# A change to a kernel

A Trainium2 kernel in raw Bass. Each change is traced through the code before it is run; then its result is given, and at the end why.

## The inputs

From the reference program:

~~~python
kernel_name = 'mk_cond_resid_d1_seqx_r2_73e926'
_drawn_inputs = setup_inputs
def setup_inputs(seed: int=0):
    np.random.seed(seed)
    _w = jnp.asarray
    def _rec_inputs():
        import jax
        import jax.numpy as jnp
        _rk = jax.random.key(seed)
        x = 0.0001044 + 1 * jax.random.normal(jax.random.fold_in(_rk, 1), (16, 512, 512), jnp.float32)
        _lenS = 512 - jax.random.randint(jax.random.fold_in(_rk, 7), (16,), 0, max(1, 512 // 4) + 1, jnp.int32)
        _lenS2 = 512 - jax.random.randint(jax.random.fold_in(_rk, 8), (16,), 0, max(1, 512 // 4) + 1, jnp.int32)
        cond_1024 = 0.00141218 + 0.997886 * jax.random.normal(jax.random.fold_in(_rk, 11), (16, 512), jnp.float32)
        return (x, cond_1024)
    x, cond_1024 = _rec_inputs()
    def _L0_cond_setup():
        import jax, jax.numpy as jnp
        import numpy as np
        B, T, C = (64, 256, 512)
        key = jax.random.key(seed)
        ks = jax.random.split(key, 17)
        s_in = 1.0 / np.sqrt(C)
        def lin(kw, kb, fan_in):
            s = 1.0 / np.sqrt(fan_in)
            W = jax.random.uniform(kw, (C, fan_in), jnp.float32, -s, s)
            b = jax.random.uniform(kb, (C,), jnp.float32, -s, s)
            return (W, b)
        Wxz, bxz = lin(ks[0], ks[1], C)
        Whz, bhz = lin(ks[2], ks[3], C)
        Wxr, bxr = lin(ks[4], ks[5], C)
        Whr, bhr = lin(ks[6], ks[7], C)
        Wxh, bxh = lin(ks[8], ks[9], C)
        Whh, bhh = lin(ks[10], ks[11], C)
        Whq, bhq = lin(ks[12], ks[13], C)
        X = jax.random.normal(ks[14], (B, T, C), jnp.float32)
        h0 = jax.random.normal(ks[15], (B, C), jnp.float32)
        return {'X': X, 'h0': h0, 'Wxz': Wxz, 'bxz': bxz, 'Whz': Whz, 'bhz': bhz, 'Wxr': Wxr, 'bxr': bxr, 'Whr': Whr, 'bhr': bhr, 'Wxh': Wxh, 'bxh': bxh, 'Whh': Whh, 'bhh': bhh, 'Whq': Whq, 'bhq': bhq}
    _L0_cond_all = _L0_cond_setup()
    _L0_cond_in = {k: v for k, v in _L0_cond_all.items() if k in ('Wxz', 'bxz', 'Whz', 'bhz', 'Wxr', 'bxr', 'Whr', 'bhr', 'Wxh', 'bxh', 'Whh', 'bhh', 'Whq', 'bhq')}
    del _L0_cond_all
    return {'x': x, 'cond_1024': cond_1024, 'L0_cond_Wxz': _L0_cond_in['Wxz'], 'L0_cond_bxz': _L0_cond_in['bxz'], 'L0_cond_Whz': _L0_cond_in['Whz'], 'L0_cond_bhz': _L0_cond_in['bhz'], 'L0_cond_Wxr': _L0_cond_in['Wxr'], 'L0_cond_bxr': _L0_cond_in['bxr'], 'L0_cond_Whr': _L0_cond_in['Whr'], 'L0_cond_bhr': _L0_cond_in['bhr'], 'L0_cond_Wxh': _L0_cond_in['Wxh'], 'L0_cond_bxh': _L0_cond_in['bxh'], 'L0_cond_Whh': _L0_cond_in['Whh'], 'L0_cond_bhh': _L0_cond_in['bhh'], 'L0_cond_Whq': _L0_cond_in['Whq'], 'L0_cond_bhq': _L0_cond_in['bhq']}
def setup_inputs(seed=0):
    import zlib
    import numpy as np
    out = dict(_drawn_inputs(seed))
    spreads = {}
    factors = {'cond_1024': 3.353,
     'L0_cond_bxz': 22.801,
     'L0_cond_Whz': 4.098,
     'L0_cond_bhz': 24.378,
     'L0_cond_Wxr': 8.0,
     'L0_cond_bxr': 200.0,
     'L0_cond_Whr': 8.0,
     'L0_cond_bhr': 200.0,
     'L0_cond_bxh': 4.701,
     'L0_cond_bhh': 4.614}
    for name, (base, spread) in spreads.items():
        noise = np.random.default_rng([zlib.crc32(name.encode()), seed]).standard_normal(out[name].shape)
        drawn = base * np.exp(spread * noise) if base else spread * noise
        out[name] = jnp.asarray(drawn.astype(out[name].dtype))
    for name, factor in factors.items():
        out[name] = (out[name] * factor).astype(out[name].dtype)
    return out
~~~

## The kernel

This version passes the check below.

~~~python
from contextlib import ExitStack
import concourse.bass as bass
from concourse import mybir
F32 = mybir.dt.float32
ALU = mybir.AluOpType
ACT = mybir.ActivationFunctionType
P = 128
G = 4
Q = 32
B = 16
C = G * P
R, Z, H = range(3)
PARTS = [(0, 1), (1, 2), (2, 4)]
N = len(PARTS)
def gru(nc, x_t, x_res, h0, w_x, w_h, w_q, b_gate, b_out, out):
    turns = x_t.shape[0]
    pairs = 2 * turns
    half = G // 2
    W = P + P // 2
    CW = G * W
    with ExitStack() as ctx:
        def sb(name, shape):
            return ctx.enter_context(nc.sbuf_tensor(name, shape, F32))
        def bank(name, banks=1):
            return ctx.enter_context(nc.psum_tensor(name, [P, 512 * banks], F32))
        def sem(name):
            return ctx.enter_context(nc.semaphore(name))
        wx = [sb(f"wx_{n}", [P, G, CW]) for n in "vu"]
        wh = [sb(f"wh{g}", [P, G, C]) for g in range(3)]
        wq = sb("wq", [P, G, C])
        w_sum = [sb(f"t{n}", [P, half, CW]) for n in range(1, 5)]
        bias_in = sb("bias_in", [P, 2, 2, W])
        bias_rows = sb("bias_rows", [P, 2, W])
        bias_out = sb("bias_out", [P, P])
        xr = sb("xr", [P, 2, G, Q])
        x_b1 = sb("x_b1", [P, half, Q])
        x_sum = {n: sb(f"s{n}", [P, half, Q]) for n in range(1, 5)}
        p16 = sb("p16", [P, W])
        p167 = sb("p167", [P, W])
        y_io = sb("y_io", [P, 2, P])
        states = sb("states", [P, 2, G, 3 * B])
        reset_state = sb("reset_state", [P, G, 2 * B])
        pre_t = [sb(f"pre_t{g}", [P, G, Q]) for g in range(3)]
        r_gate = sb("r_gate", [P, G, B])
        z_gate = sb("z_gate", [P, G, B])
        z_not = sb("z_not", [P, G, B])
        cand = sb("cand", [P, G, B])
        kept = sb("kept", [P, G, B])
        fresh = sb("fresh", [P, G, B])
        gates = [bank(f"gates{a}", 2) for a in range(2)]
        y_bank = bank("y_bank")
        p16_bank = bank("p16_bank")
        p5_bank = bank("p5_bank")
        p7_bank = bank("p7_bank")
        zeroed = sem("zeroed")
        wx_loaded = [sem("wv_loaded"), sem("wu_loaded")]
        wh_loaded = [sem(f"wh_loaded{g}") for g in range(3)]
        wq_loaded = sem("wq_loaded")
        t_ready = [sem(f"t{n}_ready") for n in range(1, 5)]
        bias_loaded = sem("bias_loaded")
        bias_ready = sem("bias_ready")
        h0_loaded = sem("h0_loaded")
        banks_primed = sem("banks_primed")
        u_filled = sem("u_filled")
        p5_filled = sem("p5_filled")
        y_filled = sem("y_filled")
        xr_loaded = sem("xr_loaded")
        xr_used = sem("xr_used")
        s1_ready = sem("s1_ready")
        s2_ready = sem("s2_ready")
        s4_ready = sem("s4_ready")
        s3_ready = sem("s3_ready")
        xb_loaded = sem("xb_loaded")
        xb_used = sem("xb_used")
        p1_done = sem("p1_done")
        p56_done = sem("p56_done")
        p7_done = sem("p7_done")
        p16_copied = sem("p16_copied")
        p167_ready = sem("p167_ready")
        va_put = sem("va_put")
        ua_put = sem("ua_put")
        vb_put = sem("vb_put")
        ub_put = sem("ub_put")
        y_loaded = [sem("y_loaded0"), sem("y_loaded1")]
        y_projected = sem("y_projected")
        y_added = sem("y_added")
        stored = [sem("stored0"), sem("stored1")]
        pre_done = [sem("r_pre_done"), sem("z_pre_done"), sem("h_pre_done")]
        r_turned = [sem(f"r_turned{h}") for h in range(N)]
        z_turned = sem("z_turned")
        h_turned = [sem(f"h_turned{h}") for h in range(N)]
        r_ready = [sem(f"r_ready{h}") for h in range(N)]
        z_ready = sem("z_ready")
        cand_ready = [sem(f"cand_ready{h}") for h in range(N)]
        reset_ready = [sem(f"reset_ready{h}") for h in range(N)]
        fresh_ready = [sem(f"fresh_ready{h}") for h in range(N)]
        state_ready = [sem(f"state_ready{h}") for h in range(N)]
        block = ctx.enter_context(nc.Block())
        Z_AT = 512 - P
        R_AT = (512, 512 + W)
        H_AT = 512 + P // 2
        def flat(t):
            return t.rearrange("p m b -> p (m b)")
        def v_cols(par):
            return gates[par][:, Z_AT:Z_AT + W]
        def u_cols(par):
            return gates[par][:, H_AT:H_AT + W]
        def gate_rows(g, par, rows):
            if g == R:
                return gates[par][rows, 512:512 + 2 * W].rearrange("p (a c) -> p a c", a=2)[:, :, 0:P // 2]
            at = Z_AT if g == Z else H_AT
            return gates[par][rows, at:at + P]
        def gate_part(g, par, a, b):
            at = R_AT[a // half] - (a // half) * (P // 2) if g == R else Z_AT if g == Z else H_AT
            return gates[par][:, at + Q * a:at + Q * b]
        def state_before(c):
            par, s = divmod(c, 2)
            return states[:, 1 - par, :, 2 * B:3 * B] if s == 0 else states[:, par, :, B:2 * B]
        def turn_loop(eng, turn):
            turn(0, first=True, last=False)
            with eng.Fori(1, turns - 1) as i:
                turn(i, first=False, last=False)
            turn(turns - 1, first=False, last=True)
        @block.sync
        def _(sp):
            def load_xr(n):
                sp.dma_start(xr[:], x_t[n]).then_inc(xr_loaded, 16)
            def load_xb(n):
                sp.dma_start(x_b1[:], x_t[n][:, 1, half:G]).then_inc(xb_loaded, 16)
            def load_res(k, par):
                sp.dma_start(y_io[:, par], x_res[k]).then_inc(y_loaded[par], 16)
            def store(k, par):
                sp.wait_ge(y_added, k + 1)
                sp.dma_start(out[k], y_io[:, par]).then_inc(stored[par], 16)
            def turn(i, first, last):
                if not last:
                    sp.wait_ge(xr_used, i + 1)
                    sp.wait_ge(s3_ready, i + 1)
                    load_xr(i + 1)
                for par in range(2):
                    if par == 1 and not last:
                        sp.wait_ge(xb_used, i + 1)
                        load_xb(i + 1)
                    if not first:
                        store(2 * i - 2 + par, par)
                        sp.wait_ge(stored[par], 16 * i)
                        load_res(2 * i + par, par)
            load_xr(0)
            sp.dma_start(wx[0][:], w_x[0]).then_inc(wx_loaded[0], 16)
            sp.dma_start(bias_in[:], b_gate).then_inc(bias_loaded, 16)
            sp.dma_start(wx[1][:], w_x[1]).then_inc(wx_loaded[1], 16)
            sp.wait_ge(zeroed, 2)
            sp.dma_start(states[:, 1, :, 2 * B:3 * B], h0).then_inc(h0_loaded, 16)
            for g in range(3):
                sp.dma_start(wh[g][:], w_h[g]).then_inc(wh_loaded[g], 16)
            load_xb(0)
            sp.dma_start(bias_out[:], b_out).then_inc(wq_loaded, 16)
            sp.dma_start(wq[:], w_q).then_inc(wq_loaded, 16)
            load_res(0, 0)
            load_res(1, 1)
            turn_loop(sp, turn)
            for par in range(2):
                store(pairs - 2 + par, par)
            for par in range(2):
                sp.wait_ge(stored[par], 16 * turns)
        @block.gpsimd
        def _(pool):
            def sum_1(n):
                pool.wait_ge(xr_loaded, 16 * (n + 1))
                nc.gpsimd.tensor_tensor(x_sum[1][:], xr[:, 1, 0:half], xr[:, 1, half:G], ALU.add).then_inc(s1_ready, 1)
            def sum_2(n):
                pool.wait_ge(s1_ready, n + 1)
                nc.gpsimd.tensor_tensor(x_sum[2][:], x_sum[1][:], xr[:, 0, 0:half], ALU.subtract).then_inc(s2_ready, 1)
            def sum_4(n):
                pool.wait_ge(s2_ready, n + 1)
                nc.gpsimd.tensor_tensor(x_sum[4][:], xr[:, 0, half:G], x_sum[2][:], ALU.subtract).then_inc(s4_ready, 1)
            def sum_3():
                nc.gpsimd.tensor_tensor(x_sum[3][:], xr[:, 0, 0:half], xr[:, 1, 0:half], ALU.subtract
                                        ).then_inc(s3_ready, 1)
            def turn(i, first, last):
                if not last:
                    pool.wait_ge(state_ready[N - 1], 4 * i + 2)
                    if first:
                        pool.wait_ge(p56_done, 1)
                    sum_1(i + 1)
                    pool.wait_ge(state_ready[N - 1], 4 * i + 3)
                    sum_2(i + 1)
                    sum_4(i + 1)
                    pool.wait_ge(state_ready[N - 1], 4 * i + 4)
                    sum_3()
            nc.gpsimd.memset(states[:], 0.0).then_inc(zeroed, 1)
            nc.gpsimd.memset(reset_state[:], 0.0).then_inc(zeroed, 1)
            sum_1(0)
            sum_2(0)
            sum_3()
            pool.wait_ge(wx_loaded[1], 16)
            nc.gpsimd.tensor_tensor(w_sum[2][:], wx[1][:, half:G], wx[1][:, 0:half], ALU.subtract
                                    ).then_inc(t_ready[2], 1)
            pool.wait_ge(t_ready[1], 1)
            nc.gpsimd.tensor_tensor(w_sum[3][:], wx[0][:, half:G], w_sum[1][:], ALU.subtract).then_inc(t_ready[3], 1)
            turn_loop(pool, turn)
        @block.tensor
        def _(pe):
            ALL, WIDE, NARROW = (0, W), (0, P), (P, W)
            def products(to, at, of, w, m, cols, start=False, stop=False):
                a, b = cols
                for j in range(G):
                    mm = nc.tensor.matmul(to[Q * j:Q * (j + 1), at + a:at + b], of[:, m, :], w[:, m, W * j + a:W * j + b],
                                          start=start, stop=stop, skip_group_check=True)
                return mm
            def project_y(k, par, first, end):
                if first == 0:
                    pe.wait_ge(y_filled, k + 1)
                for m in range(first, end):
                    for j in range(G):
                        mm = nc.tensor.matmul(y_bank[Q * j:Q * (j + 1), 0:P], states[:, par, m, B:3 * B],
                                              wq[:, m, P * j:P * (j + 1)], start=False, stop=(m == G - 1),
                                              skip_group_check=True)
                if end == G:
                    mm.then_inc(y_projected, 1)
            def recur(g, i, c, first=False):
                t = 4 * i + c
                par, s = divmod(c, 2)
                if first and c == 0:
                    pe.wait_ge(wh_loaded[g], 16)
                for m in range(G):
                    for h, (a, _) in enumerate(PARTS):
                        if m == a and g == R:
                            pe.wait_ge(state_ready[h], t + 1)
                        if m == a and g == H:
                            pe.wait_ge(reset_ready[h], t + 1)
                    if g == H:
                        of = reset_state[:, m, B:2 * B] if s == 0 else reset_state[:, m, :]
                    else:
                        of = state_before(c)[:, m] if s == 0 else states[:, par, m, 0:2 * B]
                    rows = B if s == 0 else 2 * B
                    for j in range(G):
                        w = wh[g][:, m, P * j:P * (j + 1)]
                        if g == R:
                            w = w.rearrange("p (a c) -> p a c", a=2)
                        mm = nc.tensor.matmul(gate_rows(g, par, slice(Q * j, Q * j + rows)), of, w, start=False,
                                              stop=(m == G - 1), skip_group_check=True)
                mm.then_inc(pre_done[g], 1)
            def p1(m, cols):
                return products(p16_bank, 0, xr[:, 0, 0:half], wx[0][:, 0:half], m, cols,
                                start=(m == 0 and cols[0] == 0), stop=(m == half - 1))
            def p6(m, cols):
                return products(p16_bank, 0, x_sum[2], w_sum[1], m, cols, stop=(m == half - 1))
            def p5(m):
                return products(p5_bank, 0, x_sum[1], w_sum[0], m, ALL, stop=(m == half - 1))
            def p7(m, cols):
                return products(p7_bank, 0, x_sum[3], w_sum[2], m, cols, start=(m == 0 and cols[0] == 0),
                                stop=(m == half - 1))
            def p2(m, cols):
                return products(gates[0], Z_AT, xr[:, 0, half:G], wx[0][:, half:G], m, cols)
            def p3(m):
                return products(gates[0], H_AT, x_sum[4], wx[1][:, half:G], m, ALL)
            def p4(m, cols):
                return products(gates[1], Z_AT, x_b1, w_sum[3], m, cols)
            def turn(i, first, last):
                recur(R, i, 0, first)
                recur(Z, i, 0, first)
                if not first:
                    pe.wait_ge(s3_ready, i + 1)
                    p7(0, WIDE)
                recur(H, i, 0, first)
                if first:
                    pe.wait_ge(s2_ready, 1)
                    pe.wait_ge(t_ready[1], 1)
                    for m in range(half):
                        p6(m, ALL)
                    pe.wait_ge(p5_filled, 1)
                    for m in range(half):
                        mm = p5(m)
                    mm.then_inc(p56_done, 1)
                    pe.wait_ge(s3_ready, 1)
                    pe.wait_ge(t_ready[2], 1)
                    p7(0, WIDE)
                p7(0, NARROW)
                p7(1, ALL).then_inc(p7_done, 1)
                if not first:
                    project_y(2 * i - 1, 1, 0, G)
                recur(R, i, 1)
                recur(Z, i, 1)
                if not last:
                    pe.wait_ge(xr_loaded, 16 * (i + 2))
                    if first:
                        pe.wait_ge(p16_copied, 1)
                    p1(0, WIDE)
                recur(H, i, 1)
                if not last:
                    p1(0, NARROW)
                    p1(1, ALL).then_inc(p1_done, 1)
                pe.wait_ge(xb_loaded, 16 * (i + 1))
                if first:
                    pe.wait_ge(t_ready[3], 1)
                pe.wait_ge(vb_put, i + 1)
                for m in range(half):
                    for cols in (WIDE, NARROW):
                        mm = p4(m, cols)
                mm.then_inc(xb_used, 1)
                if not last:
                    pe.wait_ge(s1_ready, i + 2)
                    pe.wait_ge(p5_filled, i + 2)
                    p5(0)
                recur(R, i, 2)
                recur(Z, i, 2)
                if not last:
                    pe.wait_ge(s2_ready, i + 2)
                    pe.wait_ge(va_put, i + 2)
                    p6(0, WIDE)
                recur(H, i, 2)
                if not last:
                    p6(0, NARROW)
                    p6(1, ALL)
                    p5(1).then_inc(p56_done, 1)
                if first:
                    pe.wait_ge(wq_loaded, 2 * 16)
                project_y(2 * i, 0, 0, G if last else G - 1)
                recur(R, i, 3)
                recur(Z, i, 3)
                if not last:
                    p2(0, WIDE)
                recur(H, i, 3)
                if not last:
                    project_y(2 * i, 0, G - 1, G)
                    pe.wait_ge(ua_put, i + 1)
                    p2(0, NARROW)
                    for cols in (WIDE, NARROW):
                        p2(1, cols)
                    pe.wait_ge(s4_ready, i + 1)
                    for m in range(half):
                        mm = p3(m)
                    mm.then_inc(xr_used, 1)
            pe.wait_ge(zeroed, 2)
            zeros = reset_state[:, 0, :], flat(reset_state[:])
            for j in range(G):
                rows = slice(Q * j, Q * (j + 1))
                for to, at in ((gates[0], Z_AT), (gates[0], 512), (gates[1], Z_AT), (gates[1], 512), (y_bank, 0), (p5_bank, 0)):
                    nc.tensor.matmul(to[rows, at:at + P], *zeros, start=True, stop=True)
                for to, at in ((gates[0], 512), (gates[1], 512), (p5_bank, 0)):
                    mm = nc.tensor.matmul(to[rows, at + P:at + 2 * P], *zeros, start=False, stop=True,
                                          skip_group_check=True)
            mm.then_inc(banks_primed, 1)
            pe.wait_ge(xr_loaded, 16)
            pe.wait_ge(wx_loaded[0], 16)
            for m in range(half):
                mm = p1(m, ALL)
            mm.then_inc(p1_done, 1)
            pe.wait_ge(va_put, 1)
            pe.wait_ge(u_filled, 1)
            for m in range(half):
                for cols in (WIDE, NARROW):
                    p2(m, cols)
            pe.wait_ge(wx_loaded[1], 16)
            for m in range(G):
                mm = products(gates[0], H_AT, xr[:, 0], wx[1], m, ALL)
            mm.then_inc(xr_used, 1)
            turn_loop(pe, turn)
            for h in range(N):
                pe.wait_ge(state_ready[h], 2 * pairs + 1)
            project_y(pairs - 1, 1, 0, G)
        @block.scalar
        def _(act):
            def fill_p5():
                nc.scalar.copy(p5_bank[:, 0:W], bias_rows[:, 1]).then_inc(p5_filled, 1)
            def fill_y(k):
                act.wait_ge(y_added, k)
                nc.scalar.copy(y_bank[:, 0:P], bias_out[:]).then_inc(y_filled, 1)
            def copy_p16(n):
                act.wait_ge(p56_done, n + 1)
                nc.scalar.copy(p16[:], p16_bank[:, 0:W]).then_inc(p16_copied, 1)
            def turn(i, first, last):
                for c in range(4):
                    t = 4 * i + c
                    mine = slice(B * (c % 2), B * (c % 2 + 1))
                    if c == 1 and first:
                        copy_p16(0)
                    elif c == 3 and not last:
                        copy_p16(i + 1)
                    for h, (a, b) in enumerate(PARTS):
                        act.wait_ge(r_turned[h], t + 1)
                        nc.scalar.activation(r_gate[:, a:b], pre_t[R][:, a:b, mine], ACT.Sigmoid
                                             ).then_inc(r_ready[h], 1)
                    act.wait_ge(z_turned, t + 1)
                    nc.scalar.activation(z_not[:], pre_t[Z][:, :, mine], ACT.Sigmoid, scale=-1.0)
                    nc.scalar.activation(z_gate[:], pre_t[Z][:, :, mine], ACT.Sigmoid).then_inc(z_ready, 1)
                    if c == 0 and not first:
                        fill_y(2 * i - 1)
                    elif c == 1 and not last:
                        act.wait_ge(ub_put, i + 1)
                        fill_p5()
                    elif c == 2 and first:
                        act.wait_ge(wq_loaded, 2 * 16)
                        nc.scalar.copy(y_bank[:, 0:P], bias_out[:]).then_inc(y_filled, 1)
                    elif c == 2:
                        fill_y(2 * i)
                    elif c == 3 and last:
                        fill_y(pairs - 1)
                    for h, (a, b) in enumerate(PARTS):
                        act.wait_ge(h_turned[h], t + 1)
                        nc.scalar.activation(cand[:, a:b], pre_t[H][:, a:b, mine], ACT.Tanh
                                             ).then_inc(cand_ready[h], 1)
            act.wait_ge(bias_ready, 1)
            act.wait_ge(banks_primed, 1)
            act.wait_ge(va_put, 1)
            nc.scalar.copy(u_cols(0), bias_rows[:, 1]).then_inc(u_filled, 1)
            fill_p5()
            turn_loop(act, turn)
        @block.vector
        def _(dve):
            def turn_pre(g, par, part, done):
                a, b = part
                nc.vector.transpose(flat(pre_t[g][:, a:b]), gate_part(g, par, a, b)).then_inc(done, 1)
            def add_y(k, par, loads):
                dve.wait_ge(y_loaded[par], 16 * loads)
                dve.wait_ge(y_projected, k + 1)
                nc.vector.tensor_tensor(y_io[:, par, :], y_bank[:, 0:P], y_io[:, par, :], ALU.add
                                        ).then_inc(y_added, 1)
            def put_va(n):
                dve.wait_ge(p1_done, n + 1)
                nc.vector.tensor_tensor(v_cols(0), p16_bank[:, 0:W], bias_rows[:, 0], ALU.add).then_inc(va_put, 1)
            def put_ua(n):
                dve.wait_ge(p16_copied, n + 1)
                nc.vector.tensor_tensor(u_cols(0), p16[:], p5_bank[:, 0:W], ALU.add).then_inc(ua_put, 1)
            def put_ub(n, first):
                if first:
                    dve.wait_ge(p16_copied, 1)
                dve.wait_ge(p7_done, n + 1)
                nc.vector.tensor_tensor(p167[:], p16[:], p7_bank[:, 0:W], ALU.add).then_inc(p167_ready, 1)
                dve.wait_ge(p167_ready, n + 1)
                nc.vector.tensor_tensor(u_cols(1), p167[:], p5_bank[:, 0:W], ALU.add).then_inc(ub_put, 1)
            def put_vb():
                nc.vector.tensor_tensor(v_cols(1), p167[:], bias_rows[:, 0], ALU.add).then_inc(vb_put, 1)
            def take_fresh(t, h):
                a, b = PARTS[h]
                dve.wait_ge(cand_ready[h], t + 1)
                nc.vector.tensor_tensor(fresh[:, a:b], z_not[:, a:b], cand[:, a:b], ALU.mult
                                        ).then_inc(fresh_ready[h], 1)
            def renew(t, h, new):
                a, b = PARTS[h]
                dve.wait_ge(fresh_ready[h], t + 1)
                nc.vector.tensor_tensor(new[:, a:b], fresh[:, a:b], kept[:, a:b], ALU.add
                                        ).then_inc(state_ready[h], 1)
            def turn(i, first, last):
                for c in range(4):
                    t = 4 * i + c
                    par, s = divmod(c, 2)
                    old, new = state_before(c), state_before((c + 1) % 4)
                    if c == 0 and not first:
                        add_y(2 * i - 2, 0, i)
                    elif c == 1:
                        put_ub(i, first)
                    elif c == 2:
                        if not last:
                            put_va(i + 1)
                        if not first:
                            add_y(2 * i - 1, 1, i)
                    elif c == 3 and not last:
                        put_ua(i + 1)
                    dve.wait_ge(pre_done[R], t + 1)
                    for h in range(N):
                        turn_pre(R, par, PARTS[h], r_turned[h])
                    for h, (a, b) in enumerate(PARTS):
                        dve.wait_ge(r_ready[h], t + 1)
                        nc.vector.tensor_tensor(reset_state[:, a:b, B:2 * B], r_gate[:, a:b], old[:, a:b], ALU.mult
                                                ).then_inc(reset_ready[h], 1)
                    dve.wait_ge(pre_done[Z], t + 1)
                    turn_pre(Z, par, (0, G), z_turned)
                    if c == 1:
                        put_vb()
                    elif c == 3 and last:
                        add_y(pairs - 2, 0, turns)
                    dve.wait_ge(z_ready, t + 1)
                    nc.vector.tensor_tensor(kept[:], z_gate[:], old, ALU.mult)
                    dve.wait_ge(pre_done[H], t + 1)
                    for h in range(N):
                        turn_pre(H, par, PARTS[h], h_turned[h])
                    take_fresh(t, 0)
                    take_fresh(t, 1)
                    renew(t, 0, new)
                    take_fresh(t, 2)
                    renew(t, 1, new)
                    renew(t, 2, new)
            dve.wait_ge(bias_loaded, 16)
            nc.vector.tensor_tensor(bias_rows[:], bias_in[:, 0], bias_in[:, 1], ALU.add).then_inc(bias_ready, 1)
            dve.wait_ge(bias_ready, 1)
            dve.wait_ge(banks_primed, 1)
            put_va(0)
            dve.wait_ge(wx_loaded[1], 16)
            nc.vector.tensor_tensor(w_sum[0][:], wx[1][:, 0:half], wx[0][:, 0:half], ALU.subtract
                                    ).then_inc(t_ready[0], 1)
            dve.wait_ge(t_ready[0], 1)
            nc.vector.tensor_tensor(w_sum[1][:], wx[1][:, half:G], w_sum[0][:], ALU.subtract).then_inc(t_ready[1], 1)
            dve.wait_ge(h0_loaded, 16)
            for h in range(N):
                dve.sem_inc(state_ready[h], 1)
            turn_loop(dve, turn)
            add_y(pairs - 1, 1, turns)
_W = "L0_cond_"
def kernel(**inputs):
    import numpy as _np
    import concourse.bacc as _bacc
    from concourse import mybir as _mybir
    from concourse.bass_utils import run_bass_kernel_spmd as _run
    x = _np.asarray(inputs["x"])
    batch, steps, chans = x.shape
    pairs = steps // 2
    def by_block(v):
        return v.reshape(*v.shape[:-1], G, Q, G).swapaxes(-1, -2).reshape(v.shape)
    def weight(name, blocked):
        w = _np.asarray(inputs[_W + name]).T.reshape(P, G, C)
        return by_block(w) if blocked else w
    def bias(name):
        return _np.asarray(inputs[_W + name])
    def in_vu(r, z, h):
        r, z, h = (v.reshape(*v.shape[:-1], G, P) for v in (r, z, h))
        return _np.concatenate([z, r[..., :P // 2], h, r[..., P // 2:]], axis=-1)
    def in_rows(v):
        return _np.repeat(v.reshape(G, -1), Q, axis=0)
    data = {
        "x_t": x.reshape(batch, pairs // 2, 2, 2, P, G).transpose(1, 4, 2, 5, 3, 0).reshape(pairs // 2, P, 2, G, Q),
        "x_res": x.reshape(batch, pairs, 2, G, P).transpose(1, 3, 2, 0, 4).reshape(pairs, P, P),
        "h0": _np.asarray(inputs["cond_1024"]).T.reshape(P, G, batch),
        "b_gate": _np.stack([in_rows(in_vu(*(by_block(bias(a + g)) for g in "rzh"))).reshape(P, 2, -1)
                             for a in ("bx", "bh")], axis=1),
        "b_out": in_rows(bias("bhq")),
        "w_q": weight("Whq", False),
    }
    vu = in_vu(*(weight("Wx" + g, True) for g in "rzh"))
    for n, part in zip("vu", _np.split(vu, 2, axis=-1)):
        data["w_x" + n] = part.reshape(P, G, -1)
    for g in "rzh":
        data["w_h" + g] = weight("Wh" + g, True)
    nc = _bacc.Bacc("TRN2", target_bir_lowering=False, num_devices=1)
    arrays, a = {}, {}
    for name, v in data.items():
        v = _np.ascontiguousarray(v)
        arrays[f"in_{name}"] = v
        a[name] = nc.dram_tensor(f"in_{name}", v.shape, _mybir.dt.from_np(v.dtype), kind="ExternalInput").ap()
    out = nc.dram_tensor("out", (pairs, P, P), _mybir.dt.float32, kind="ExternalOutput").ap()
    gru(nc, a["x_t"], a["x_res"], a["h0"], [a["w_x" + n] for n in "vu"], [a["w_h" + g] for g in "rzh"], a["w_q"],
        a["b_gate"], a["b_out"], out)
    r = _run(nc, [arrays], core_ids=[0])
    y = _np.asarray(r.results[0]["out"]).reshape(pairs, G, 2, batch, P)
    return _np.ascontiguousarray(y.transpose(3, 0, 2, 1, 4)).reshape(batch, steps, chans)
~~~

## The check

Each version is built for the chip and then run in the instruction-level simulator with its race detector on. The run must end, and the outputs must be finite and agree with the reference within bounds. A version can fail by a data race, a semaphore race, a deadlock, NaN or inf, wrong values, a read of memory that it has not written, or a refusal by the build. The simulator fills memory that was never written with NaN and refuses most reads of bytes that still belong to an earlier tile.

## Change 1, to the kernel above

~~~diff
--- before.py
+++ after.py
@@ -18,6 +18,7 @@
     half = G // 2
     W = P + P // 2
     CW = G * W
+    YW = P // 2
     with ExitStack() as ctx:
         def sb(name, shape):
             return ctx.enter_context(nc.sbuf_tensor(name, shape, F32))
@@ -37,6 +38,11 @@
         x_sum = {n: sb(f"s{n}", [P, half, Q]) for n in range(1, 5)}
         p16 = sb("p16", [P, W])
         p167 = sb("p167", [P, W])
+        wq_sum = [sb(f"yt{n}", [P, half, G * YW]) for n in range(1, 5)]
+        h_sum = {n: sb(f"ys{n}", [P, half, Q]) for n in range(1, 5)}
+        q16 = sb("q16", [P, YW])
+        q167 = sb("q167", [P, YW])
+        bias_q = sb("bias_q", [P, 3 * YW])
         y_io = sb("y_io", [P, 2, P])
         states = sb("states", [P, 2, G, 3 * B])
         reset_state = sb("reset_state", [P, G, 2 * B])
@@ -56,6 +62,7 @@
         wx_loaded = [sem("wv_loaded"), sem("wu_loaded")]
         wh_loaded = [sem(f"wh_loaded{g}") for g in range(3)]
         wq_loaded = sem("wq_loaded")
+        bias_out_loaded = sem("bias_out_loaded")
         t_ready = [sem(f"t{n}_ready") for n in range(1, 5)]
         bias_loaded = sem("bias_loaded")
         bias_ready = sem("bias_ready")
@@ -63,6 +70,7 @@
         banks_primed = sem("banks_primed")
         u_filled = sem("u_filled")
         p5_filled = sem("p5_filled")
+        q_filled = sem("q_filled")
         y_filled = sem("y_filled")
         xr_loaded = sem("xr_loaded")
         xr_used = sem("xr_used")
@@ -81,6 +89,21 @@
         ua_put = sem("ua_put")
         vb_put = sem("vb_put")
         ub_put = sem("ub_put")
+        yt_ready = [sem(f"yt{n}_ready") for n in range(1, 5)]
+        bias_q_ready = sem("bias_q_ready")
+        ys13_ready = sem("ys13_ready")
+        ys2_ready = sem("ys2_ready")
+        ys4_ready = sem("ys4_ready")
+        q1_done = sem("q1_done")
+        q2_done = sem("q2_done")
+        q6_done = sem("q6_done")
+        q57_done = sem("q57_done")
+        q34_done = sem("q34_done")
+        q16_copied = sem("q16_copied")
+        q167_ready = sem("q167_ready")
+        yv_a_put = sem("yv_a_put")
+        y_u_put = sem("y_u_put")
+        yv_b_put = sem("yv_b_put")
         y_loaded = [sem("y_loaded0"), sem("y_loaded1")]
         y_projected = sem("y_projected")
         y_added = sem("y_added")
@@ -99,6 +122,7 @@
         Z_AT = 512 - P
         R_AT = (512, 512 + W)
         H_AT = 512 + P // 2
+        Q16_AT, Q5_AT, Q7_AT, Y_AT = 0, YW, 2 * YW, (3 * YW, 3 * YW + P)
         def flat(t):
             return t.rearrange("p m b -> p (m b)")
         def v_cols(par):
@@ -154,7 +178,7 @@
             for g in range(3):
                 sp.dma_start(wh[g][:], w_h[g]).then_inc(wh_loaded[g], 16)
             load_xb(0)
-            sp.dma_start(bias_out[:], b_out).then_inc(wq_loaded, 16)
+            sp.dma_start(bias_out[:], b_out).then_inc(bias_out_loaded, 16)
             sp.dma_start(wq[:], w_q).then_inc(wq_loaded, 16)
             load_res(0, 0)
             load_res(1, 1)
@@ -177,17 +201,34 @@
             def sum_3():
                 nc.gpsimd.tensor_tensor(x_sum[3][:], xr[:, 0, 0:half], xr[:, 1, 0:half], ALU.subtract
                                         ).then_inc(s3_ready, 1)
+            def output_sums():
+                low, high = (wq[:].rearrange("p m (j c) -> p m j c", j=G)[:, :, :, c:c + YW] for c in (0, YW))
+                t1, t2, t3, t4 = (t[:].rearrange("p m (j c) -> p m j c", j=G) for t in wq_sum)
+                pool.wait_ge(bias_out_loaded, 16)
+                nc.gpsimd.tensor_copy(bias_q[:, 0:YW], bias_out[:, 0:YW])
+                nc.gpsimd.tensor_tensor(bias_q[:, YW:2 * YW], bias_out[:, YW:P], bias_out[:, 0:YW], ALU.subtract)
+                nc.gpsimd.memset(bias_q[:, 2 * YW:3 * YW], 0.0).then_inc(bias_q_ready, 1)
+                pool.wait_ge(wq_loaded, 16)
+                nc.gpsimd.tensor_tensor(t1, high[:, 0:half], low[:, 0:half], ALU.subtract).then_inc(yt_ready[0], 1)
+                pool.wait_ge(yt_ready[0], 1)
+                nc.gpsimd.tensor_tensor(t2, high[:, half:G], t1, ALU.subtract).then_inc(yt_ready[1], 1)
+                nc.gpsimd.tensor_tensor(t3, high[:, half:G], high[:, 0:half], ALU.subtract).then_inc(yt_ready[2], 1)
+                pool.wait_ge(yt_ready[1], 1)
+                nc.gpsimd.tensor_tensor(t4, low[:, half:G], t2, ALU.subtract).then_inc(yt_ready[3], 1)
             def turn(i, first, last):
+                if first:
+                    output_sums()
                 if not last:
                     pool.wait_ge(state_ready[N - 1], 4 * i + 2)
                     if first:
                         pool.wait_ge(p56_done, 1)
                     sum_1(i + 1)
-                    pool.wait_ge(state_ready[N - 1], 4 * i + 3)
+                    pool.wait_ge(z_turned, 4 * i + 2)
                     sum_2(i + 1)
+                    pool.wait_ge(z_turned, 4 * i + 3)
+                    sum_3()
+                    pool.wait_ge(z_turned, 4 * i + 4)
                     sum_4(i + 1)
-                    pool.wait_ge(state_ready[N - 1], 4 * i + 4)
-                    sum_3()
             nc.gpsimd.memset(states[:], 0.0).then_inc(zeroed, 1)
             nc.gpsimd.memset(reset_state[:], 0.0).then_inc(zeroed, 1)
             sum_1(0)
@@ -208,16 +249,41 @@
                     mm = nc.tensor.matmul(to[Q * j:Q * (j + 1), at + a:at + b], of[:, m, :], w[:, m, W * j + a:W * j + b],
                                           start=start, stop=stop, skip_group_check=True)
                 return mm
-            def project_y(k, par, first, end):
-                if first == 0:
-                    pe.wait_ge(y_filled, k + 1)
-                for m in range(first, end):
+            def y_product(at, of, w):
+                for m in range(half):
                     for j in range(G):
-                        mm = nc.tensor.matmul(y_bank[Q * j:Q * (j + 1), 0:P], states[:, par, m, B:3 * B],
-                                              wq[:, m, P * j:P * (j + 1)], start=False, stop=(m == G - 1),
-                                              skip_group_check=True)
-                if end == G:
-                    mm.then_inc(y_projected, 1)
+                        mm = nc.tensor.matmul(y_bank[Q * j:Q * (j + 1), at:at + YW], of(m), w(m, j), start=False,
+                                              stop=(m == half - 1), skip_group_check=True)
+                return mm
+            def state(par, part):
+                return lambda m: states[:, par, part * half + m, B:3 * B]
+            def state_sum(n):
+                return lambda m: h_sum[n][:, m, :]
+            def wq_part(part, col):
+                return lambda m, j: wq[:, part * half + m, P * j + col:P * j + col + YW]
+            def wq_of(n):
+                return lambda m, j: wq_sum[n - 1][:, m, YW * j:YW * (j + 1)]
+            def q1():
+                y_product(Q16_AT, state(0, 0), wq_part(0, 0)).then_inc(q1_done, 1)
+            def q2():
+                y_product(Y_AT[0], state(0, 1), wq_part(1, 0)).then_inc(q2_done, 1)
+            def q3():
+                y_product(Y_AT[0] + YW, state_sum(4), wq_part(1, YW)).then_inc(q34_done, 1)
+            def q4():
+                y_product(Y_AT[1], state(1, 1), wq_of(4))
+            def q5():
+                y_product(Q5_AT, state_sum(1), wq_of(1))
+            def q6():
+                y_product(Q16_AT, state_sum(2), wq_of(2)).then_inc(q6_done, 1)
+            def q7():
+                y_product(Q7_AT, state_sum(3), wq_of(3)).then_inc(q57_done, 1)
+            def project_y(par):
+                for m in range(G):
+                    for j in range(G):
+                        mm = nc.tensor.matmul(y_bank[Q * j:Q * (j + 1), Y_AT[par]:Y_AT[par] + P],
+                                              states[:, par, m, B:3 * B], wq[:, m, P * j:P * (j + 1)], start=False,
+                                              stop=(m == G - 1), skip_group_check=True)
+                return mm
             def recur(g, i, c, first=False):
                 t = 4 * i + c
                 par, s = divmod(c, 2)
@@ -246,8 +312,8 @@
                                 start=(m == 0 and cols[0] == 0), stop=(m == half - 1))
             def p6(m, cols):
                 return products(p16_bank, 0, x_sum[2], w_sum[1], m, cols, stop=(m == half - 1))
-            def p5(m):
-                return products(p5_bank, 0, x_sum[1], w_sum[0], m, ALL, stop=(m == half - 1))
+            def p5(m, cols):
+                return products(p5_bank, 0, x_sum[1], w_sum[0], m, cols, stop=(m == half - 1))
             def p7(m, cols):
                 return products(p7_bank, 0, x_sum[3], w_sum[2], m, cols, start=(m == 0 and cols[0] == 0),
                                 stop=(m == half - 1))
@@ -261,8 +327,9 @@
                 recur(R, i, 0, first)
                 recur(Z, i, 0, first)
                 if not first:
-                    pe.wait_ge(s3_ready, i + 1)
-                    p7(0, WIDE)
+                    pe.wait_ge(yt_ready[3], 1)
+                    pe.wait_ge(ys2_ready, i)
+                    q6()
                 recur(H, i, 0, first)
                 if first:
                     pe.wait_ge(s2_ready, 1)
@@ -271,26 +338,29 @@
                         p6(m, ALL)
                     pe.wait_ge(p5_filled, 1)
                     for m in range(half):
-                        mm = p5(m)
+                        mm = p5(m, ALL)
                     mm.then_inc(p56_done, 1)
-                    pe.wait_ge(s3_ready, 1)
                     pe.wait_ge(t_ready[2], 1)
-                    p7(0, WIDE)
-                p7(0, NARROW)
+                pe.wait_ge(s3_ready, i + 1)
+                p7(0, ALL)
                 p7(1, ALL).then_inc(p7_done, 1)
                 if not first:
-                    project_y(2 * i - 1, 1, 0, G)
-                recur(R, i, 1)
-                recur(Z, i, 1)
+                    pe.wait_ge(q16_copied, i)
+                    q5()
+                    q7()
                 if not last:
                     pe.wait_ge(xr_loaded, 16 * (i + 2))
                     if first:
                         pe.wait_ge(p16_copied, 1)
                     p1(0, WIDE)
+                recur(R, i, 1)
+                recur(Z, i, 1)
+                if not last:
+                    p1(0, NARROW)
+                    p1(1, NARROW)
                 recur(H, i, 1)
                 if not last:
-                    p1(0, NARROW)
-                    p1(1, ALL).then_inc(p1_done, 1)
+                    p1(1, WIDE).then_inc(p1_done, 1)
                 pe.wait_ge(xb_loaded, 16 * (i + 1))
                 if first:
                     pe.wait_ge(t_ready[3], 1)
@@ -302,28 +372,40 @@
                 if not last:
                     pe.wait_ge(s1_ready, i + 2)
                     pe.wait_ge(p5_filled, i + 2)
-                    p5(0)
+                    p5(0, ALL)
+                    p5(1, NARROW)
                 recur(R, i, 2)
                 recur(Z, i, 2)
+                if not first:
+                    if last:
+                        pe.wait_ge(yv_b_put, i)
+                    else:
+                        pe.wait_ge(q_filled, i + 1)
+                    q4()
+                recur(H, i, 2)
                 if not last:
                     pe.wait_ge(s2_ready, i + 2)
                     pe.wait_ge(va_put, i + 2)
-                    p6(0, WIDE)
-                recur(H, i, 2)
-                if not last:
-                    p6(0, NARROW)
+                    p6(0, ALL)
                     p6(1, ALL)
-                    p5(1).then_inc(p56_done, 1)
-                if first:
-                    pe.wait_ge(wq_loaded, 2 * 16)
-                project_y(2 * i, 0, 0, G if last else G - 1)
+                    p5(1, WIDE).then_inc(p56_done, 1)
+                if not first:
+                    pe.wait_ge(ys4_ready, i)
+                    q3()
+                if not last:
+                    if first:
+                        pe.wait_ge(wq_loaded, 16)
+                        pe.wait_ge(q_filled, 1)
+                    q1()
                 recur(R, i, 3)
                 recur(Z, i, 3)
                 if not last:
                     p2(0, WIDE)
                 recur(H, i, 3)
-                if not last:
-                    project_y(2 * i, 0, G - 1, G)
+                if last:
+                    pe.wait_ge(y_filled, 2)
+                    project_y(0)
+                else:
                     pe.wait_ge(ua_put, i + 1)
                     p2(0, NARROW)
                     for cols in (WIDE, NARROW):
@@ -332,13 +414,15 @@
                     for m in range(half):
                         mm = p3(m)
                     mm.then_inc(xr_used, 1)
+                    pe.wait_ge(yv_a_put, i + 1)
+                    q2()
             pe.wait_ge(zeroed, 2)
             zeros = reset_state[:, 0, :], flat(reset_state[:])
             for j in range(G):
                 rows = slice(Q * j, Q * (j + 1))
                 for to, at in ((gates[0], Z_AT), (gates[0], 512), (gates[1], Z_AT), (gates[1], 512), (y_bank, 0), (p5_bank, 0)):
                     nc.tensor.matmul(to[rows, at:at + P], *zeros, start=True, stop=True)
-                for to, at in ((gates[0], 512), (gates[1], 512), (p5_bank, 0)):
+                for to, at in ((gates[0], 512), (gates[1], 512), (p5_bank, 0), (y_bank, 0), (y_bank, P), (y_bank, 2 * P)):
                     mm = nc.tensor.matmul(to[rows, at + P:at + 2 * P], *zeros, start=False, stop=True,
                                           skip_group_check=True)
             mm.then_inc(banks_primed, 1)
@@ -359,14 +443,16 @@
             turn_loop(pe, turn)
             for h in range(N):
                 pe.wait_ge(state_ready[h], 2 * pairs + 1)
-            project_y(pairs - 1, 1, 0, G)
+            project_y(1).then_inc(y_projected, 1)
         @block.scalar
         def _(act):
             def fill_p5():
                 nc.scalar.copy(p5_bank[:, 0:W], bias_rows[:, 1]).then_inc(p5_filled, 1)
-            def fill_y(k):
-                act.wait_ge(y_added, k)
-                nc.scalar.copy(y_bank[:, 0:P], bias_out[:]).then_inc(y_filled, 1)
+            def fill_q():
+                nc.scalar.copy(y_bank[:, 0:3 * YW], bias_q[:]).then_inc(q_filled, 1)
+            def copy_q1(i):
+                act.wait_ge(q1_done, i + 1)
+                nc.scalar.copy(y_bank[:, Y_AT[0]:Y_AT[0] + YW], y_bank[:, Q16_AT:Q16_AT + YW]).then_inc(yv_a_put, 1)
             def copy_p16(n):
                 act.wait_ge(p56_done, n + 1)
                 nc.scalar.copy(p16[:], p16_bank[:, 0:W]).then_inc(p16_copied, 1)
@@ -376,8 +462,24 @@
                     mine = slice(B * (c % 2), B * (c % 2 + 1))
                     if c == 1 and first:
                         copy_p16(0)
-                    elif c == 3 and not last:
-                        copy_p16(i + 1)
+                    elif c == 2:
+                        if first:
+                            act.wait_ge(bias_q_ready, 1)
+                        else:
+                            act.wait_ge(y_u_put, i)
+                            nc.scalar.copy(y_bank[:, Y_AT[1]:Y_AT[1] + YW], q167[:]).then_inc(yv_b_put, 1)
+                        if not last:
+                            fill_q()
+                    elif c == 3:
+                        if not last:
+                            copy_p16(i + 1)
+                        if not first:
+                            act.wait_ge(y_added, 2 * i)
+                        if not last:
+                            copy_q1(i)
+                        else:
+                            for par in range(2):
+                                nc.scalar.copy(y_bank[:, Y_AT[par]:Y_AT[par] + P], bias_out[:]).then_inc(y_filled, 1)
                     for h, (a, b) in enumerate(PARTS):
                         act.wait_ge(r_turned[h], t + 1)
                         nc.scalar.activation(r_gate[:, a:b], pre_t[R][:, a:b, mine], ACT.Sigmoid
@@ -386,17 +488,11 @@
                     nc.scalar.activation(z_not[:], pre_t[Z][:, :, mine], ACT.Sigmoid, scale=-1.0)
                     nc.scalar.activation(z_gate[:], pre_t[Z][:, :, mine], ACT.Sigmoid).then_inc(z_ready, 1)
                     if c == 0 and not first:
-                        fill_y(2 * i - 1)
+                        act.wait_ge(q6_done, i)
+                        nc.scalar.copy(q16[:], y_bank[:, Q16_AT:Q16_AT + YW]).then_inc(q16_copied, 1)
                     elif c == 1 and not last:
                         act.wait_ge(ub_put, i + 1)
                         fill_p5()
-                    elif c == 2 and first:
-                        act.wait_ge(wq_loaded, 2 * 16)
-                        nc.scalar.copy(y_bank[:, 0:P], bias_out[:]).then_inc(y_filled, 1)
-                    elif c == 2:
-                        fill_y(2 * i)
-                    elif c == 3 and last:
-                        fill_y(pairs - 1)
                     for h, (a, b) in enumerate(PARTS):
                         act.wait_ge(h_turned[h], t + 1)
                         nc.scalar.activation(cand[:, a:b], pre_t[H][:, a:b, mine], ACT.Tanh
@@ -412,11 +508,29 @@
             def turn_pre(g, par, part, done):
                 a, b = part
                 nc.vector.transpose(flat(pre_t[g][:, a:b]), gate_part(g, par, a, b)).then_inc(done, 1)
-            def add_y(k, par, loads):
+            def add_y(par, loads):
                 dve.wait_ge(y_loaded[par], 16 * loads)
-                dve.wait_ge(y_projected, k + 1)
-                nc.vector.tensor_tensor(y_io[:, par, :], y_bank[:, 0:P], y_io[:, par, :], ALU.add
+                nc.vector.tensor_tensor(y_io[:, par, :], y_bank[:, Y_AT[par]:Y_AT[par] + P], y_io[:, par, :], ALU.add
                                         ).then_inc(y_added, 1)
+            def state_sums(i):
+                h_a0, h_a1, h_b0, h_b1 = (states[:, par, part * half:(part + 1) * half, B:3 * B]
+                                          for par in range(2) for part in range(2))
+                for h in range(N):
+                    dve.wait_ge(state_ready[h], 4 * i + 1)
+                nc.vector.tensor_tensor(h_sum[1][:], h_b0, h_b1, ALU.add)
+                nc.vector.tensor_tensor(h_sum[3][:], h_a0, h_b0, ALU.subtract).then_inc(ys13_ready, 1)
+                dve.wait_ge(ys13_ready, i)
+                nc.vector.tensor_tensor(h_sum[2][:], h_sum[1][:], h_a0, ALU.subtract).then_inc(ys2_ready, 1)
+                dve.wait_ge(ys2_ready, i)
+                nc.vector.tensor_tensor(h_sum[4][:], h_a1, h_sum[2][:], ALU.subtract).then_inc(ys4_ready, 1)
+            def put_y(i):
+                q5, q7 = (y_bank[:, at:at + YW] for at in (Q5_AT, Q7_AT))
+                dve.wait_ge(q16_copied, i)
+                dve.wait_ge(q57_done, i)
+                nc.vector.tensor_tensor(q167[:], q16[:], q7, ALU.add).then_inc(q167_ready, 1)
+                nc.vector.tensor_tensor(y_bank[:, Y_AT[0] + YW:Y_AT[0] + P], q16[:], q5, ALU.add)
+                dve.wait_ge(q167_ready, i)
+                nc.vector.tensor_tensor(y_bank[:, Y_AT[1] + YW:Y_AT[1] + P], q167[:], q5, ALU.add).then_inc(y_u_put, 1)
             def put_va(n):
                 dve.wait_ge(p1_done, n + 1)
                 nc.vector.tensor_tensor(v_cols(0), p16_bank[:, 0:W], bias_rows[:, 0], ALU.add).then_inc(va_put, 1)
@@ -448,16 +562,21 @@
                     par, s = divmod(c, 2)
                     old, new = state_before(c), state_before((c + 1) % 4)
                     if c == 0 and not first:
-                        add_y(2 * i - 2, 0, i)
+                        state_sums(i)
                     elif c == 1:
                         put_ub(i, first)
-                    elif c == 2:
+                    elif c == 2 and not first:
+                        put_y(i)
+                    elif c == 3:
+                        if not first:
+                            dve.wait_ge(q34_done, i)
+                            if not last:
+                                dve.wait_ge(q1_done, i + 1)
+                            add_y(0, i)
                         if not last:
-                            put_va(i + 1)
+                            put_ua(i + 1)
                         if not first:
-                            add_y(2 * i - 1, 1, i)
-                    elif c == 3 and not last:
-                        put_ua(i + 1)
+                            add_y(1, i)
                     dve.wait_ge(pre_done[R], t + 1)
                     for h in range(N):
                         turn_pre(R, par, PARTS[h], r_turned[h])
@@ -469,8 +588,8 @@
                     turn_pre(Z, par, (0, G), z_turned)
                     if c == 1:
                         put_vb()
-                    elif c == 3 and last:
-                        add_y(pairs - 2, 0, turns)
+                    elif c == 2 and not last:
+                        put_va(i + 1)
                     dve.wait_ge(z_ready, t + 1)
                     nc.vector.tensor_tensor(kept[:], z_gate[:], old, ALU.mult)
                     dve.wait_ge(pre_done[H], t + 1)
@@ -496,7 +615,9 @@
             for h in range(N):
                 dve.sem_inc(state_ready[h], 1)
             turn_loop(dve, turn)
-            add_y(pairs - 1, 1, turns)
+            dve.wait_ge(y_projected, 1)
+            for par in range(2):
+                add_y(par, turns)
 _W = "L0_cond_"
 def kernel(**inputs):
     import numpy as _np
~~~

### Trace

1. Hunks in order.
   - `YW` = 64. New SBUF: `wq_sum` (4×2048 B per partition), `h_sum` (4×256 B), `q16`, `q167`, `bias_q`.
   - New semaphores. `bias_out` gets its own load semaphore, so `wq_loaded` reaches only 16.
   - `y_bank` columns: Q16 0:64, Q5 64:128, Q7 128:192, Y_A 192:320, Y_B 320:448.
   - Pool: `output_sums`, with `sum_2`, `sum_3` and `sum_4` retimed on `z_turned`.
   - Tensor: `project_y` becomes q1..q7 (kept only for the last two pairs). Parts of `p1`, `p5`, `p6` and `p7` move, and `y_bank` priming is widened.
   - Scalar: `fill_q`, `copy_q1`, the q16 copy, the copy into Y_B, and late bias fills.
   - Vector: `state_sums`, `put_y`, `put_va` moved, `add_y` moved to c=3.

2. Space and operands. Growth is about 10.5 KB on roughly 100 KB, and PSUM stays at 8 banks. The `output_sums` views have three free dims, 2×4×64, equal on all operands, all in SBUF, so Pool touches no PSUM. `put_y` takes one PSUM input per instruction (`q16[:], q7`). PSUM writes are fp32.

3. Priming. Per quadrant, `(y_bank, 0)` with start=True sets 0:128, then at+P writes 128:256, 256:384 and 384:512 with start=False. On clear bits these overwrite zeros and set the bits. No later matmul into `y_bank` has start=True, so every q product adds onto engine-written data, as the Trainium skill's PSUM page says of set bits.

4. Arithmetic. S1=B0+B1, S2=S1−A0, S3=A0−B0, S4=A1−S2. T1=high0−low0, T2=high1−T1, T3=high1−high0, T4=low1−T2.
   - Y_A low = q1+q2. Y_A high = (q1+q6)+q5+q3. Y_B low = q167+q4. Y_B high = q167+q5. This is Winograd's form with the sign of T4 absorbed.
   - Bias: Q16 holds low and Q5 holds high−low, so every high half gets high and every low half gets low.

5. Which states do the products see? `q1` in turn i follows H2. R2 waited for `state_ready` 4i+3, so both steps of pair A are in `states[:,0,:,B:3B]`. `q2` follows H3 of turn i, and the next overwrite is in turn i+1 c=0 after `pre_done[H]`. `q4` in turn i reads `states[:,1,2:4]` of turn i−1 before H2; the c=2 renew needs `pre_done[H]`, later on the queue. `state_sums(i)` runs at c=0 before any renew of turn i.

6. `y_bank` walk, middle turn i.
   - `q6` waits `ys2_ready` i. ACT waits `q6_done` i and copies Q16. `q5` and `q7` wait `q16_copied` i. DVE `put_y` waits `q57_done` i.
   - ACT waits `y_u_put` i, writes Y_B low and runs `fill_q`. `q4` waits `q_filled` i+1. Then come q3 and q1.
   - DVE waits `q34_done` i and `q1_done` i+1 and does both adds. ACT waits `y_added` 2i, then does `copy_q1`. `q2` waits `yv_a_put` i+1. The next `q6` follows `q2` on the same queue.
   - No two engines hold the bank together. `q34_done` sits on q3 while q4 has none; the TensorE page says MATMULs complete in program order.

7. Turn 0: ACT waits `bias_q_ready`, `fill_q` gives `q_filled` 1, and `q1` waits `wq_loaded` 16 and `q_filled` 1. `copy_q1(0)` needs `q1_done` 1, and DVE does not touch the bank. Turn 1: `y_added` reaches 2 = 2i. Last turn: no `fill_q`, and `q4` waits `yv_b_put` i, incremented once per turn from 1. After `y_added` 2i ACT fills Y_A and Y_B, `project_y(0)` waits `y_filled` 2, and the tail waits `y_projected`. Total `y_added` is 2(turns−1)+2 = pairs.

8. Does `bias_out` lose its wait on ACT? The `wq_loaded` 32 wait is gone, but `bias_q_ready` comes from Pool after `pool.wait_ge(bias_out_loaded, 16)`. `bias_q_ready` sits on the last of three Pool instructions. Each core runs them in program order and completion needs all eight cores, so it covers the other two. No instruction there reads another's output.

9. SBUF reuse. `h_sum` is overwritten in turn i+1; DVE already waited `q57_done` i and `q34_done` i. `h_sum[1]` has no increment, but `ys13_ready` on the following DVE instruction is awaited before it is read. `q167` is rewritten after ACT's read through `yv_b_put`/`q_filled`, `q4`, `q34_done`. `q16` is rewritten by ACT after the earlier `y_u_put`. The weight sums q4..q7 read all precede `yt_ready[3]`.

10. Pool retiming. `sum_3` waits `z_turned` 4i+3, and DVE waited `p7_done` i+1 at c=1, so `x_sum[3]` is free. `sum_4` comes last: `load_xr(i+2)` waits `xr_used` i+2, which follows `p3`, which waits `s4_ready` i+1. `sum_2` needs only c=1's Z, while `p6` comes after H2. No cycle appears.

11. Moved input products.
   - `p1(0, WIDE)` moves before R1. The old p16 reader, `copy_p16(i)`, ran at c=3 of turn i−1 before gates that R0 depends on; turn 0 waits `p16_copied` 1. Its start clears the bank; both NARROW parts and `p1(1, WIDE)` come later. `p1_done` is on the last.
   - `p5` is split with start=False on a filled bank. `p7(0, ALL)` starts once.
   - `put_va` now follows Z's transpose at c=2. It writes `gates[0]` while the recurrence uses `gates[1]`, and `p6` waits `va_put` i+2 after H2, whose inputs DVE produces earlier.

12. Could c=3 deadlock? ACT does `copy_p16` before waiting `y_added` 2i. DVE's `put_ua` needs only that copy and then `add_y(1, i)` follows. PE's q3 and q1 precede R3. SP's store of pair 2i−2 waits for turn i c=3; load_xr(i+1) precedes it and `load_xb(i+1)` is needed only in turn i+1. `y_loaded` 16·i was issued in turn i−1 or the prologue. The cycle does not form.

13. Weighing: no fault was found. The riskiest new access is ACT's `copy_q1`, reading and writing a bank that DVE has just read and PE has just written. `act.wait_ge(y_added, 2 * i)`, `act.wait_ge(q1_done, i + 1)` and `pe.wait_ge(yv_a_put, i + 1)` close it. The forecast is a pass, with residual risk in the new Pool views and the many counts.

Verdict before the run: it passes the check (chance of passing: 87 in 100).

### Result

The version passed the check. It also gave the right result on a Trainium2 chip.

## Why change 1 passed

A near version failed with a data race:

~~~text
PsumBankConflict: PSUM bank conflict (core 0): DVE READ(y_bank) and the earlier PE WRITE(y_bank) both use PSUM bank 4, partitions 0-31, and nothing orders them: the earlier instruction is PE instruction #42513 and engine DVE is only synchronized with PE instructions through #42500.
Prior Instruction I-1374 :  PE Matmult out=[dt.float32@y_bank_set+320:[[512, 32], [1, 128]]] in=[dt.float32@wq_set+1536:[[2048, 128], [1, 128]], dt.float32@states_set+352:[[384, 128], [1, 32]]] start_tensor_calc=False stop_tensor_calc=True tile_size=(128, 32) tile_position=(0, 0) 
[cut]
~~~

From that version to this one:

~~~diff
--- before.py
+++ after.py
@@ -106,5 +106,5 @@
         yv_b_put = sem("yv_b_put")
         y_loaded = [sem("y_loaded0"), sem("y_loaded1")]
-        y_projected = [sem("y_projected0"), sem("y_projected1")]
+        y_projected = sem("y_projected")
         y_added = sem("y_added")
         stored = [sem("stored0"), sem("stored1")]
@@ -284,5 +284,5 @@
                                               states[:, par, m, B:3 * B], wq[:, m, P * j:P * (j + 1)], start=False,
                                               stop=(m == G - 1), skip_group_check=True)
-                mm.then_inc(y_projected[par], 1)
+                return mm
             def recur(g, i, c, first=False):
                 t = 4 * i + c
@@ -444,5 +444,5 @@
             for h in range(N):
                 pe.wait_ge(state_ready[h], 2 * pairs + 1)
-            project_y(1)
+            project_y(1).then_inc(y_projected, 1)
         @block.scalar
         def _(act):
@@ -616,6 +616,6 @@
                 dve.sem_inc(state_ready[h], 1)
             turn_loop(dve, turn)
+            dve.wait_ge(y_projected, 1)
             for par in range(2):
-                dve.wait_ge(y_projected[par], 1)
                 add_y(par, turns)
 _W = "L0_cond_"
~~~

The near version broke in the tail. Both last outputs share `y_bank`: `project_y(0)` writes columns 192:320 and `project_y(1)` writes 320:448, while DVE reads both ranges through `add_y`. The PSUM page gives the rule: synchronise per bank and quadrant, since disjoint columns still collide.

In this version only the final projection increments, `project_y(1).then_inc(y_projected, 1)`, and `dve.wait_ge(y_projected, 1)` stands before both adds. Matmuls complete in program order, as the TensorE page states, so one increment covers both projections and no PE write to the bank remains.

The near version incremented `y_projected[par]` per projection and waited inside the loop. `add_y(0, turns)` could start after `project_y(0)`, with `project_y(1)` still writing. The message fits. The write is at `y_bank_set+320`, which is `Y_AT[1]`. Operands `wq_set+1536` and `states_set+352` give m = 3, j = 0, the thirteenth of `project_y(1)`'s 16 matmuls. #42513 is thirteen past #42500, so DVE was likely ordered only through `project_y(0)`'s last matmul. The DVE instruction is cut from the message; `add_y(0, turns)` is the likely reader.

In the loop, at c=3 and the end of a middle turn, `q34_done`, `q1_done`, `y_added` and `yv_a_put` hand the bank over in turn; the earlier handovers use `q6_done`, `q16_copied`, `q57_done`, `y_u_put` and `q_filled`.

The trace in hindsight. The forecast was right. Step 6 decided the loop by following `y_bank` through every handover. Step 7 reached the tail but said only "the tail waits `y_projected`", without asking whether that one wait covers both projections before `add_y(0, turns)`; the near version broke exactly there. Step 13 named `copy_q1` as the riskiest access instead. Recounted: SBUF growth 10,496 bytes, eight PSUM banks, and `y_added` ending at `pairs`. The pass settles the doubts kept about the Pool views and the counts; the correct result on the chip agrees.

To carry over. When several results are packed into one PSUM bank at different columns, check that the wait before a read of one column range also covers the other engine's pending writes to the remaining ranges, in the epilogue as well as in the loop.
